# A change to a kernel

A Trainium2 kernel in Tile. Each change is traced through the code before it is run; then its result is given, and at the end why.

## The kernel

This version passes the check below.

~~~python
from contextlib import ExitStack
import concourse.bass as bass
import concourse.tile as tile
from concourse import mybir
from concourse._compat import with_exitstack
from concourse.masks import make_identity
F32 = mybir.dt.float32
BF16 = mybir.dt.bfloat16
I32 = mybir.dt.int32
AF = mybir.ActivationFunctionType
ALU = mybir.AluOpType
AX = mybir.AxisListType
PSUM = bass.MemoryType.PSUM
P = 128
N_HEAD = 16
HD = 16
STRIP = 32
PARTS = 128 // STRIP
GROUP = 4
NG = N_HEAD // GROUP
AUG = HD + 1
ROPE_BASE = 2500
LN_EPS = 1e-5
NEG = -1.0e30
CH = 512
TPC = CH // P
BLOCK = 16
QRING = 6
ORDERED = (
    mybir.EngineType.PE,
    mybir.EngineType.DVE,
    mybir.EngineType.Activation,
    mybir.EngineType.Pool,
)
MAGIC = 1.5 * 2.0**22
EXPONENT = 0x7F800000
NUDGE = 1.0 - 1.5 * 2.0**-23
@with_exitstack
def layer_kernel(
    ctx: ExitStack,
    tc: tile.TileContext,
    x: bass.AP,
    wq: bass.AP,
    bq: bass.AP,
    wk: bass.AP,
    bk: bass.AP,
    wv: bass.AP,
    bv: bass.AP,
    wo: bass.AP,
    bo: bass.AP,
    w_gate: bass.AP,
    w_up: bass.AP,
    w_down: bass.AP,
    rope: bass.AP,
    out: bass.AP,
):
    nc = tc.nc
    B, T, E = x.shape
    I = w_gate.shape[0]
    NT = T // P
    NC = T // CH
    KE = E // P
    KI = -(-I // P)
    IH = I // 2
    NBLK = E // P
    HEADS = N_HEAD // NBLK
    const = ctx.enter_context(tc.tile_pool(name="const", bufs=1))
    att = ctx.enter_context(tc.tile_pool(name="att", bufs=2))
    exps = ctx.enter_context(tc.tile_pool(name="exps", bufs=6))
    pre = ctx.enter_context(tc.tile_pool(name="pre", bufs=1))
    ffn = ctx.enter_context(tc.tile_pool(name="ffn", bufs=2))
    ps_s = ctx.enter_context(tc.tile_pool(name="ps_s", bufs=3, space=PSUM))
    ps_a = ctx.enter_context(tc.tile_pool(name="ps_a", bufs=1, space=PSUM))
    ps_m = ctx.enter_context(tc.tile_pool(name="ps_m", bufs=1, space=PSUM))
    ident = const.tile([P, P], F32, name="ident")
    make_identity(nc, ident)
    def triangle(name, sign):
        full = pre.tile([P, PARTS, P], F32, tag="xnT", name="tri")
        nc.gpsimd.memset(full, 0.0)
        for strip in range(PARTS):
            part = full[strip * STRIP : (strip + 1) * STRIP]
            nc.gpsimd.affine_select(
                out=part,
                in_=part,
                compare_op=ALU.is_ge,
                fill=NEG,
                base=0,
                pattern=[[-sign * STRIP, PARTS], [sign, P]],
                channel_multiplier=-sign,
            )
        t = const.tile([P, PARTS, P], BF16, name=name)
        nc.vector.tensor_copy(t, full)
        return t
    mask_q = triangle("mask_q", 1)
    mask_k = triangle("mask_k", -1)
    pick = const.tile([P, STRIP], BF16, name="pick")
    for strip in range(PARTS):
        rows = slice(strip * STRIP, (strip + 1) * STRIP)
        nc.vector.tensor_copy(pick[rows], ident[rows, rows])
    minus_half = const.tile([P, 1], F32, name="minus_half")
    nc.gpsimd.memset(minus_half, -0.5)
    mslots = []
    for n in range(2):
        t = const.tile([P, TPC, GROUP, STRIP], F32, name=f"mslots{n}")
        nc.gpsimd.memset(t, 0.0)
        mslots.append(t)
    qring = []
    for n in range(QRING):
        t = const.tile([P, CH], F32, name=f"qT{n}")
        nc.gpsimd.memset(t, 0.0)
        qring.append(t)
    bqk = const.tile([P, 2, NBLK], F32, name="bqk")
    brows = pre.tile([2 * NBLK, P], F32, tag="xn", name="brows", bufs=3)
    for i, vec in enumerate((bq, bk)):
        nc.scalar.dma_start(
            brows[i * NBLK : (i + 1) * NBLK], vec.rearrange("(n o) -> n o", n=NBLK)
        )
    bvb = const.tile([P, E], F32, name="bvb")
    bob = const.tile([P, E], F32, name="bob")
    nc.scalar.dma_start(bvb, bv.partition_broadcast(P))
    nc.scalar.dma_start(bob, bo.partition_broadcast(P))
    kTs, vs = {}, {}
    for c in range(NC):
        for blk in range(NBLK):
            v = const.tile([P, TPC * HEADS * AUG + HD], F32, name=f"v{c}_{blk}")
            vs[c, blk] = v
        for g in range(NG):
            kTs[c, g] = const.tile([P, CH], F32, name=f"kT{c}_{g}")
    wqkT = const.tile([P, KE, 2, E], F32, name="wqkT")
    wvT = const.tile([P, KE, E], F32, name="wvT")
    woT = const.tile([P, KE, E], F32, name="woT")
    wgT = const.tile([P, KE, I], F32, name="wgT")
    wuT = const.tile([P, KE, I], F32, name="wuT")
    wdT = const.tile([P, KI, E], F32, name="wdT")
    def small(cols, name):
        return ps_m.tile([P, CH], F32, tag="pm", name=name)[:, :cols]
    last = {}
    seen = 0
    def in_order():
        nonlocal seen
        made = nc.cur_bb.bb.instructions
        new = []
        for ins in reversed(made):
            if len(new) == len(made) - seen:
                break
            new.append(ins)
        for ins in reversed(new):
            if ins.engine not in ORDERED:
                continue
            if ins.engine in last:
                tc.add_manual_dep(
                    ins,
                    last[ins.engine],
                    mybir.DependencyInfo(
                        mybir.DependencyClass.NoSync, mybir.DependencyReason.DATA
                    ),
                    reason="order of tracing",
                )
            last[ins.engine] = ins.name
        seen = len(made)
    def deviation(pool, src):
        stats = pool.tile([P, 6], F32, tag="stats", name="stats")
        mv = pool.tile([P, 2], F32, tag="mv", name="mv")
        ve = pool.tile([P, 1], F32, tag="ve", name="ve")
        rstd = pool.tile([P, 1], F32, tag="rstd", name="rstd")
        nc.vector.bn_stats(stats, src)
        nc.vector.bn_aggr(mv, stats)
        nc.gpsimd.tensor_scalar(ve, mv[:, 1:2], LN_EPS, 1.0, ALU.add, ALU.mult)
        nc.gpsimd.tensor_tensor(rstd, ve, minus_half, ALU.pow)
        return mv, rstd
    def normed(dst, src, mv, rstd):
        nc.vector.tensor_scalar(dst, src, mv[:, 0:1], rstd, ALU.subtract, ALU.mult)
    def fp4(src, engine=nc.gpsimd, step_of=None):
        r, n = src.shape
        nb = n // BLOCK
        def blocks(t):
            return t.rearrange("p (n k) -> p n k", k=BLOCK)
        def spread(t):
            return t.unsqueeze(2).to_broadcast([r, nb, BLOCK])
        scale = ffn.tile([P, nb], F32, tag=f"scale{n}", name="scale")[:r]
        def scaled():
            inv = ffn.tile([P, nb], F32, tag=f"inv{n}", name="inv")[:r]
            nc.vector.tensor_reduce(
                scale, blocks(src), AX.X, ALU.max, apply_absolute_value=True
            )
            nc.vector.tensor_scalar(scale, scale, 1.0 / 6.0, 1e-12, ALU.mult, ALU.max)
            nc.vector.reciprocal(inv, scale)
            nc.gpsimd.tensor_scalar(inv, inv, NUDGE, 1.0, ALU.mult, ALU.mult)
            engine.tensor_tensor(blocks(src), blocks(src), spread(inv), ALU.mult)
        def rounded():
            if step_of:
                step = step_of("step")[:r, :n]
            else:
                step = ffn.tile([P, I], F32, tag="step", name="step", bufs=1)[:r, :n]
            nc.vector.tensor_scalar(
                step.bitcast(I32), src.bitcast(I32), EXPONENT, None, ALU.bitwise_and
            )
            nc.vector.tensor_scalar(step, step, 1.0, MAGIC, ALU.max, ALU.mult)
            engine.tensor_tensor(src, src, step, ALU.add)
            engine.tensor_tensor(src, src, step, ALU.subtract)
            engine.tensor_tensor(blocks(src), blocks(src), spread(scale), ALU.mult)
        return scaled, rounded
    def load_plain(w, tag, pool=pre, bufs=None):
        raw = pool.tile([P, KE, E], F32, tag=tag, name="wraw", bufs=bufs)
        nc.sync.dma_start(raw, w.rearrange("(r p) i -> p r i", p=P))
        return raw
    def transpose_plain(raw, put):
        pt = small(KE * E, "ptw").rearrange("p (k r o) -> p k r o", k=KE, r=KE)
        for k in range(KE):
            for r in range(KE):
                nc.tensor.transpose(pt[:, k, r, :], raw[:, r, k * P : (k + 1) * P], ident)
        put(pt.rearrange("p k r o -> p k (r o)"))
    def load_rounded(w, row, rows, col, cols, put):
        st = {}
        def load():
            raw = ffn.tile([P, E], F32, tag="xn", name="wr", bufs=2)[:rows, :cols]
            nc.sync.dma_start(raw, w[row : row + rows, col : col + cols])
            st["raw"] = raw
            st["scaled"], st["rounded"] = fp4(raw)
        def turn():
            pt = small(KE * P, "ptr").rearrange("p (k o) -> p k o", k=KE)
            for k in range(0, cols, P):
                n = min(P, cols - k)
                nc.tensor.transpose(
                    pt[:n, k // P, :rows], st["raw"][:, k : k + n], ident[:rows, :rows]
                )
            put(pt)
        return [
            (0, load),
            (3, lambda: st["scaled"]()),
            (2, lambda: st["rounded"]()),
            (4, turn),
        ]
    def weight_items():
        items = []
        for w, wT in ((w_gate, wgT), (w_up, wuT)):
            for row in range(0, I, P):
                rows = min(P, I - row)
                def put(pt, wT=wT, row=row, rows=rows):
                    nc.scalar.copy(wT[:, :, row : row + rows], pt[:, :, :rows])
                items.append(load_rounded(w, row, rows, 0, E, put))
        for row in range(0, E, P):
            for col in range(0, I, E):
                cols = min(E, I - col)
                def put(pt, row=row, col=col, cols=cols):
                    for k in range(0, cols, P):
                        n = min(P, cols - k)
                        nc.scalar.copy(
                            wdT[:n, (col + k) // P, row : row + P], pt[:n, k // P, :]
                        )
                items.append(load_rounded(w_down, row, P, col, cols, put))
        return items
    xnTs, qTs, maxima = {}, {}, {}
    groups = [(b, c, g) for b in range(B) for c in range(NC) for g in range(NG)]
    def norm_steps(b, c):
        st = {}
        def load(i):
            t = c * TPC + i
            if i == 0:
                xnTs[b, c] = pre.tile([P, KE, CH], F32, tag="xnT", name="xnT")
            st[i] = pre.tile([P, E], F32, tag="xn", name="xin", bufs=3)
            nc.sync.dma_start(st[i], x[b, t * P : (t + 1) * P, :])
        def spread(i):
            st[i] = st[i], *deviation(pre, st[i])
        def norm(i):
            st[i], *by = st[i]
            normed(st[i], st[i], *by)
        def turn(i):
            pt = small(KE * P, "ptx").rearrange("p (k o) -> p k o", k=KE)
            for k in range(KE):
                nc.tensor.transpose(pt[:, k, :], st[i][:, k * P : (k + 1) * P], ident)
            nc.scalar.copy(xnTs[b, c][:, :, i * P : (i + 1) * P], pt)
        steps = []
        for i in range(TPC + 3):
            for what, lag in ((turn, 3), (norm, 2), (spread, 1), (load, 0)):
                if 0 <= i - lag < TPC:
                    steps.append((1, lambda what=what, at=i - lag: what(at)))
        return steps
    def project_steps(b, c, blk):
        cols = slice(blk * P, (blk + 1) * P)
        st = {}
        def begin():
            if b == 0:
                nc.gpsimd.memset(vs[c, blk], 1.0)
                for g in range(2 * blk, 2 * blk + 2):
                    nc.gpsimd.memset(kTs[c, g], -1.0)
            st["cs"] = pre.tile([P, 2, CH], F32, tag="cs", name="cs")
            nc.sync.dma_start(
                st["cs"].rearrange("p s q -> p (s q)"),
                rope[:, c * 2 * CH : (c + 1) * 2 * CH],
            )
        def product(i):
            xnT = xnTs[b, c]
            pj = ps_s.tile([P, 2, CH], F32, tag="ps", name="pj")[:, 0, :]
            qb = pre.tile([P, CH], F32, tag="qb", name="qb")
            for k in range(KE):
                nc.tensor.matmul(
                    pj,
                    lhsT=wqkT[:, k, i, cols],
                    rhs=xnT[:, k, :],
                    start=(k == 0),
                    stop=(k == KE - 1),
                )
            nc.scalar.activation(qb, pj, AF.Identity, bias=bqk[:, i, blk : blk + 1])
            st["qb"] = qb
        def turned(i):
            t1 = pre.tile([P, CH], F32, tag="t1", name="t1", bufs=2)
            t2 = pre.tile([P, CH], F32, tag="t2", name="t2")
            nc.vector.stream_shuffle(t2, st["qb"], [n ^ (HD // 2) for n in range(32)])
            nc.gpsimd.tensor_tensor(t1, st["qb"], st["cs"][:, 0, :], ALU.mult)
            nc.gpsimd.tensor_tensor(t2, t2, st["cs"][:, 1, :], ALU.mult)
            nc.gpsimd.tensor_tensor(t1, t1, t2, ALU.add)
            st["turned"] = t1
        def laid_out(i):
            for g in range(2 * blk, 2 * blk + 2):
                if i == 0:
                    n = groups.index((b, c, g))
                    assert n < QRING or groups[n - QRING] in maxima
                    qTs[b, c, g] = qring[n % QRING]
                dst = kTs[c, g] if i else qTs[b, c, g]
                for s in range(GROUP):
                    at = HD * (GROUP * (g % 2) + s)
                    nc.sync.dma_start(
                        dst[STRIP * s : STRIP * s + HD], st["turned"][at : at + HD]
                    )
        def values():
            pv = small(CH, "pv").rearrange("p (i o) -> p i o", i=TPC)
            for i in range(TPC):
                for k in range(KE):
                    nc.tensor.matmul(
                        pv[:, i, :],
                        lhsT=xnTs[b, c][:, k, i * P : (i + 1) * P],
                        rhs=wvT[:, k, cols],
                        start=(k == 0),
                        stop=(k == KE - 1),
                    )
            nc.vector.tensor_tensor(
                vs[c, blk][:, : TPC * HEADS * AUG].rearrange(
                    "p (i h e) -> p i h e", i=TPC, e=AUG
                )[:, :, :, 1:],
                pv.rearrange("p i (h e) -> p i h e", e=HD),
                bvb[:, cols]
                .rearrange("p (h e) -> p h e", e=HD)
                .unsqueeze(1)
                .to_broadcast([P, TPC, HEADS, HD]),
                ALU.add,
            )
        return [
            (0, begin),
            (4, lambda: product(0)),
            (1.5, lambda: turned(0)),
            (4.5, lambda: laid_out(0)),
            (4, lambda: product(1)),
            (1.5, lambda: turned(1)),
            (4.5, lambda: laid_out(1)),
            (1, values),
        ]
    def strip(t, s, rows, *rest):
        return t[(slice(STRIP * s, STRIP * s + rows), *rest)]
    def masked(sc, d, col, mask):
        for u in range(PARTS):
            at = col + STRIP * u
            for h in range(2):
                nc.tensor.matmul(
                    sc[:, h, at : at + STRIP],
                    lhsT=strip(mask, 2 * d + h, STRIP, u),
                    rhs=strip(pick, 2 * d + h, STRIP),
                    start=False,
                    stop=(u == PARTS - 1),
                )
    half_used = 1
    def half_of(pair):
        nonlocal half_used
        half_used = pair.pop(pair.index(1 - half_used) if 1 - half_used in pair else 0)
        return half_used
    def max_steps(b, c, g):
        steps = []
        st = {}
        slots = mslots[g % 2]
        def one(i, kc, pair):
            qT = qTs[b, c, g]
            kT = kTs[kc, g]
            if kc == 0 and len(pair) == 2 and c:
                st["parts"] = att.tile([P, GROUP, NC], F32, tag="parts", name="parts", bufs=3)
            d = half_of(pair)
            heads = slice(2 * d, 2 * d + 2)
            cols = CH if kc < c else (i + 1) * P
            sc = ps_s.tile([P, 2, CH], F32, tag="ps", name="sc")
            for h in range(2):
                nc.tensor.matmul(
                    sc[:, h, :cols],
                    lhsT=strip(qT, 2 * d + h, HD, slice(i * P, (i + 1) * P)),
                    rhs=strip(kT, 2 * d + h, HD, slice(0, cols)),
                    start=True,
                    stop=(kc < c),
                )
            if kc == c:
                masked(sc, d, cols - P, mask_q)
            dst = st["parts"][:, heads, kc] if c else slots[:, i, heads, HD]
            nc.vector.tensor_reduce(dst, sc[:, :, :cols], AX.X, ALU.max)
            if c and kc == c and not pair:
                nc.vector.tensor_reduce(
                    slots[:, i, :, HD], st["parts"][:, :, : c + 1], AX.X, ALU.max
                )
        def turn():
            pt = small(CH, "ptm")
            nc.tensor.matmul(pt, lhsT=ident, rhs=qTs[b, c, g], start=True, stop=False)
            for i in range(TPC):
                nc.tensor.matmul(
                    pt[:, i * P : (i + 1) * P],
                    lhsT=slots[:, i].rearrange("p s d -> p (s d)"),
                    rhs=ident,
                    start=False,
                    stop=(i == TPC - 1),
                )
            qm = att.tile([P, CH], F32, tag="qm", name="qm", bufs=3)
            nc.scalar.copy(qm, pt)
            maxima[b, c, g] = qm
        for i in range(TPC):
            for kc in range(c + 1):
                pair = [0, 1]
                for _ in range(2):
                    steps.append(lambda i=i, kc=kc, pair=pair: one(i, kc, pair))
        return steps, turn
    rows = {}
    def value_steps(b, c, g):
        nk = TPC * (c + 1)
        st = {}
        def offset(j):
            return max(0, j - TPC * c) * P
        def score(j, pair):
            kT = kTs[j // TPC, g]
            qm = maxima[b, c, g]
            d = half_of(pair)
            off = offset(j)
            sc = ps_s.tile([P, 2, CH], F32, tag="ps", name="sx")
            ex = exps.tile([P, 2, CH], F32, tag="ex", name="ex")
            st[j, d] = ex
            jj = (j % TPC) * P
            for h in range(2):
                nc.tensor.matmul(
                    sc[:, h, off:],
                    lhsT=strip(kT, 2 * d + h, AUG, slice(jj, jj + P)),
                    rhs=strip(qm, 2 * d + h, AUG, slice(off, CH)),
                    start=True,
                    stop=(j < TPC * c),
                )
            if j >= TPC * c:
                masked(sc, d, off, mask_k)
            nc.scalar.activation(ex[:, :, off:], sc[:, :, off:], AF.Exp, scale=HD**-0.5)
        def weigh(j):
            if j == 0:
                st["av"] = ps_a.tile([P, CH], F32, tag="av", name="av")
            v = vs[j // TPC, g // 2]
            off = offset(j)
            for d in range(2):
                for h in range(2):
                    s = 2 * d + h
                    at = ((j % TPC) * HEADS + GROUP * (g % 2) + s) * AUG
                    nc.tensor.matmul(
                        st["av"][STRIP * s : STRIP * (s + 1), off:],
                        lhsT=v[:, at : at + STRIP],
                        rhs=st[j, d][:, h, off:],
                        start=(j == 0),
                        stop=(j == nk - 1),
                    )
        def close():
            st["avs"] = att.tile([P, CH], F32, tag="avs", name="avs", bufs=1)
            nc.scalar.copy(st["avs"], st["av"])
        def divide():
            pt = small(CH, "pty").rearrange("p (i s d) -> p i s d", i=TPC, s=GROUP)
            for i in range(TPC):
                nc.tensor.transpose(
                    pt[:, i].rearrange("p s d -> p (s d)"),
                    st["avs"][:, i * P : (i + 1) * P],
                    ident,
                )
            den = att.tile([P, TPC, GROUP, 1], F32, tag="den", name="den")
            nc.vector.reciprocal(den, pt[:, :, :, 0:1])
            if g == 0:
                rows[b, c] = att.tile([P, TPC, E], F32, tag="y", name="y")
            wide = GROUP * HD
            nc.vector.tensor_tensor(
                rows[b, c][:, :, g * wide : (g + 1) * wide].rearrange(
                    "p i (s d) -> p i s d", d=HD
                ),
                pt[:, :, :, 1:AUG],
                den.to_broadcast([P, TPC, GROUP, HD]),
                ALU.mult,
            )
        steps = []
        for j in range(nk):
            pair = [0, 1]
            for _ in range(2):
                steps.append((True, lambda j=j, pair=pair: score(j, pair)))
            if j:
                steps.append((False, lambda j=j: weigh(j - 1)))
        steps.append((False, lambda: weigh(nk - 1)))
        steps.append((False, close))
        return steps, divide
    def transposed(src, dst):
        n = src.shape[1]
        for k0 in range(0, n, CH):
            pt = small(CH, "pth").rearrange("p (k o) -> p k o", o=P)
            full = min(TPC, (n - k0) // P)
            rest = min(CH, n - k0) - full * P
            for k in range(full + (rest > 0)):
                m = P if k < full else rest
                at = k0 + k * P
                nc.tensor.transpose(pt[:m, k, :], src[:, at : at + m], ident)
            k1 = k0 // P
            nc.scalar.copy(dst[:, k1 : k1 + full, :], pt[:, :full, :])
            if rest:
                nc.scalar.copy(dst[:rest, k1 + full, :], pt[:rest, full, :])
    def ffn_steps(b, c, i, last=False):
        st = {}
        t = c * TPC + i
        own = None
        def token(slot, tag, bufs):
            nonlocal own
            if not last:
                return ffn.tile([P, E], F32, tag=tag, name=tag, bufs=bufs)
            if own is None:
                own = att.tile([P, TPC, E], F32, tag="own", name="own", bufs=TPC)
            return own[:, slot, :]
        def wide(tag):
            if not last:
                return ffn.tile([P, KI * P], F32, tag=tag, name=tag, bufs=1)
            return exps.tile([P, 2 * CH], F32, tag="ex", name=tag)[:, : KI * P]
        def load():
            st["x0"] = token(0, "x0", 1)
            nc.sync.dma_start(st["x0"], x[b, t * P : (t + 1) * P, :])
        def turn_attended():
            nc.gpsimd.tensor_tensor(st["x0"], st["x0"], bob, ALU.add)
            st["yT"] = token(1, "xT", 2).rearrange("p (k o) -> p k o", k=KE)
            transposed(rows[b, c][:, i, :], st["yT"])
        def attended():
            po = small(E, "po")
            for k in range(KE):
                nc.tensor.matmul(
                    po,
                    lhsT=st["yT"][:, k, :],
                    rhs=woT[:, k, :],
                    start=(k == 0),
                    stop=(k == KE - 1),
                )
            st["x1"] = token(2, "x1", 2)
            nc.vector.tensor_tensor(st["x1"], po, st["x0"], ALU.add)
            st["by"] = deviation(ffn, st["x1"])
        def scaled():
            st["xn"] = token(3, "xn", 2)
            normed(st["xn"], st["x1"], *st["by"])
            first, st["rounded"] = fp4(
                st["xn"], step_of=(lambda _: token(0, "x0", 1)) if last else None
            )
            first()
        def turn_normed():
            st["xrT"] = token(1, "xT", 2).rearrange("p (k o) -> p k o", k=KE)
            transposed(st["xn"], st["xrT"])
        def gated(wT, what):
            pg = ps_s.tile([P, 2, CH], F32, tag="ps", name="pg")
            for half in range(2):
                for k in range(KE):
                    nc.tensor.matmul(
                        pg[:, half, :IH],
                        lhsT=st["xrT"][:, k, :],
                        rhs=wT[:, k, half * IH : (half + 1) * IH],
                        start=(k == 0),
                        stop=(k == KE - 1),
                    )
            if what == "gate":
                st["h"] = wide("h")[:, :I].rearrange("p (a n) -> p a n", a=2)
                nc.scalar.activation(st["h"], pg[:, :, :IH], AF.Tanh, scale=0.5)
                nc.vector.scalar_tensor_tensor(
                    st["h"], st["h"], 1.0, pg[:, :, :IH], ALU.add, ALU.mult
                )
            else:
                nc.vector.scalar_tensor_tensor(
                    st["h"], pg[:, :, :IH], 0.5, st["h"], ALU.mult, ALU.mult
                )
        def scaled_gated():
            st["hf"] = st["h"].rearrange("p a n -> p (a n)")
            first, st["rounded"] = fp4(
                st["hf"], nc.vector if last else nc.gpsimd, wide if last else None
            )
            first()
        def turn_gated():
            st["hrT"] = wide("hrT").rearrange("p (k o) -> p k o", k=KI)
            transposed(st["hf"][:, :CH], st["hrT"])
        def turn_rest():
            transposed(st["hf"][:, CH:], st["hrT"][:, TPC:, :])
        def down():
            po = small(E, "pd")
            for k in range(KI):
                n = min(P, I - k * P)
                nc.tensor.matmul(
                    po,
                    lhsT=st["hrT"][:n, k, :],
                    rhs=wdT[:n, k, :],
                    start=(k == 0),
                    stop=(k == KI - 1),
                )
            nc.vector.tensor_tensor(st["x1"], po, st["x1"], ALU.add)
            nc.sync.dma_start(out[b, t * P : (t + 1) * P, :], st["x1"])
        return [
            (0, load),
            (3, turn_attended),
            (1.5, attended),
            (3, scaled),
            (2, lambda: st["rounded"]()),
            (4, turn_normed),
            (1.5, lambda: gated(wgT, "gate")),
            (2, lambda: gated(wuT, "up")),
            (2, scaled_gated),
            (3, lambda: st["rounded"]()),
            (6, turn_gated),
            (1, turn_rest),
            (1.5, down),
        ]
    order = [(b, c) for b in range(B) for c in range(NC)]
    slots = NG * len(order)
    def run(steps):
        for step in steps:
            step()
            in_order()
    def placed(steps, lo, hi):
        lags = [lag for lag, _ in steps]
        lags[0] = 0
        at, out = 0, []
        for lag, step in zip(lags, (step for _, step in steps)):
            at += lag
            out.append((lo + (hi - lo) * at / max(sum(lags), 1), step))
        return out
    def woven(ms, vs):
        ms = list(ms)
        count = sum(score for score, _ in vs)
        total, seen, out = len(ms), 0, []
        for score, step in vs:
            if not score:
                out.append([step])
                continue
            seen += 1
            n = len(ms) - (total - round(total * seen / count))
            out.append([step] + ms[:n])
            ms = ms[n:]
        out += [ms[n : n + 2] for n in range(0, len(ms), 2)]
        return [lambda fs=fs: [f() for f in fs] for fs in out]
    place = [0]
    for n in range(slots + 1):
        cost = 0.4 * (order[n // NG][1] + 1) if n < slots else 0
        if n:
            cost += 0.6 * (order[(n - 1) // NG][1] + 1)
        place.append(place[-1] + cost)
    main = []
    left, before, behind, divides, divided = [], [], [], [], []
    for n in range(slots + 1):
        now = []
        if n < slots:
            now, turn = max_steps(*order[n // NG], n % NG)
        late = 8 if n < slots else 0
        values = before[: len(before) - late]
        steps = woven(now[:4], behind) + left
        behind = before[len(before) - late :]
        rest = woven(now[4:], values)
        rest[3:3] = divides[n - 2 : n - 1] * (n > 1)
        steps += rest
        if n < slots:
            left = [turn]
            before, divide = value_steps(*order[n // NG], n % NG)
            divides.append(divide)
        else:
            steps.append(divides[-1])
        lo, hi = place[n : n + 2]
        for i, step in enumerate(steps):
            main.append((lo + (hi - lo) * i / len(steps), step))
            if step in divides:
                divided.append(main[-1][0])
    side = []
    done = 0.1
    for m in range(1, NBLK * len(order)):
        k, blk = divmod(m, NBLK)
        at, use = place[2 * m - 2], place[2 * m]
        lo = max(done, at + 0.3 * (place[2 * m - 1] - at))
        hi = use - 0.5
        if blk == 0:
            side += placed(norm_steps(*order[k]), done, lo)
        steps = project_steps(*order[k], blk)
        if order[k][1] == 0 and k:
            free = (place[2 * m - 1] + place[2 * m]) / 2
            side += placed(steps[:6], lo, free - 0.1)
            side += placed(steps[6:], free, free + 0.2)
        else:
            side += placed(steps, lo, hi)
        done = hi
    items = weight_items()
    share = 8.0 / (len(items) + 1)
    for i, steps in enumerate(items):
        side += placed(steps, i * share, (i + 1.9) * share)
    raw_o = []
    side.append((0.2, lambda: raw_o.append(load_plain(wo, "y", att))))
    side.append(
        (1.0, lambda: transpose_plain(raw_o[0], lambda pt: nc.scalar.copy(woT, pt)))
    )
    ready = [divided[NG * k + NG - 1] + 0.01 for k in range(len(order) - 1)]
    ready[0] = max(ready[0], 8.2)
    end = place[slots]
    at = 0
    for k in range(len(order) - 1):
        lo = max(at, ready[k])
        last_k = NC - 1 if k < NC - 1 else len(order) - 1
        until = ready[last_k] if k < NC - 1 else end
        at = lo + (until - lo) / (last_k - k)
        if NG * k + 10 < slots:
            at = min(at, lo + (place[NG * k + 10] - lo) / 0.85)
        share = (at - lo) / TPC
        for i in range(TPC):
            side += placed(
                ffn_steps(*order[k], i), lo + i * share, lo + (i + 1.25) * share
            )
    rest = [step for _, step in norm_steps(*order[0])]
    run([rest[0]])
    raw_q = load_plain(wq, "t1", bufs=2)
    run(rest[1:3])
    steps = [step for _, step in project_steps(*order[0], 0)]
    raw_k = load_plain(wk, "qb")
    run([steps[0]])
    raw_v = load_plain(wv, "t2")
    transpose_plain(raw_q, lambda pt: nc.scalar.copy(wqkT[:, :, 0, :], pt))
    pt = small(2 * NBLK, "ptb")
    nc.tensor.transpose(pt, brows, ident[: 2 * NBLK, : 2 * NBLK])
    nc.scalar.copy(bqk.rearrange("p a b -> p (a b)"), pt)
    run(rest[3:])
    transpose_plain(raw_k, lambda pt: nc.scalar.copy(wqkT[:, :, 1, :], pt))
    run([steps[1]])
    transpose_plain(raw_v, lambda pt: nc.scalar.copy(wvT, pt))
    run(steps[2:])
    run(step for _, step in sorted(main + side, key=lambda at: at[0]))
    tail = []
    at = [0, 0, 1.5, 5.5, 8, 11, 12, 14.5, 17.3, 20, 26.7, 27.2, 28.2]
    for i in range(TPC):
        for n, (_, step) in enumerate(ffn_steps(*order[-1], i, True)):
            tail.append((at[n] + i * (3.5 if n < 6 else 9.5), step))
    run(step for _, step in sorted(tail, key=lambda at: at[0]))
def rope_table(t):
    import numpy as np
    half = HD // 2
    theta = np.float32(ROPE_BASE) ** (
        np.float32(-2.0) * np.arange(half, dtype=np.float32) / np.float32(HD)
    )
    theta = np.concatenate([theta, theta]).astype(np.float32)
    angle = np.arange(1, t + 1, dtype=np.float32)[:, None] * theta[None, :]
    sign = np.where(np.arange(HD) < half, -1.0, 1.0).astype(np.float32)
    both = np.stack([np.cos(angle), np.sin(angle) * sign], axis=1).astype(np.float32)
    both = both.reshape(t // CH, CH, 2, HD).transpose(3, 0, 2, 1).reshape(HD, -1)
    return np.ascontiguousarray(np.tile(both, (P // HD, 1)))
_INS = [
    "L0_attn_x",
    "L0_attn_Wq",
    "L0_attn_bq",
    "L0_attn_Wk",
    "L0_attn_bk",
    "L0_attn_Wv",
    "L0_attn_bv",
    "L0_attn_Wo",
    "L0_attn_bo",
    "L0_ffn_w_gate",
    "L0_ffn_w_up",
    "L0_ffn_w_down",
]
def kernel(**inputs):
    import numpy as _np
    import concourse.bacc as _bacc
    import concourse.tile as _tile
    from concourse import mybir as _mybir
    from concourse.bass_utils import run_bass_kernel_spmd as _run
    nc = _bacc.Bacc("TRN2", target_bir_lowering=False, num_devices=1)
    given = {name: _np.ascontiguousarray(inputs[name]) for name in _INS}
    shape = given["L0_attn_x"].shape
    given["rope"] = rope_table(shape[1])
    arrays, args = {}, []
    for name, a in given.items():
        arrays[f"in_{name}_dram"] = a
        args.append(
            nc.dram_tensor(
                f"in_{name}_dram", a.shape, _mybir.dt.from_np(a.dtype), kind="ExternalInput"
            ).ap()
        )
    args.append(
        nc.dram_tensor("out_0_dram", shape, _mybir.dt.float32, kind="ExternalOutput").ap()
    )
    with _tile.TileContext(nc) as tc:
        layer_kernel(tc, *args)
    r = _run(nc, [arrays], core_ids=[0])
    return r.results[0]["out_0_dram"]
~~~

## The check

Each version is built for the chip and then run in the instruction-level simulator with its race detector on. The run must end, and the outputs must be finite and agree with the reference within bounds. A version can fail by a data race, a semaphore race, a deadlock, NaN or inf, wrong values, a read of memory that it has not written, or a refusal by the build. The simulator fills memory that was never written with NaN and refuses most reads of bytes that still belong to an earlier tile. Tile gives a tile its slot at its first write; tiles of one tag take their slots in the order in which the code first writes them, while other ready work may be reordered; a deadlock over slots is found when the kernel is built. The race detector takes semaphore waits and drains, with what follows from them, as order. Queue order serves between TensorE's matmuls and transposes, except in the row-tile case below; on another engine it does not order a compute instruction's write after an earlier compute instruction's read, whatever the distance. It also counts as data races, when nothing orders them, two engines on one PSUM bank and 32-partition quadrant, reads included; two matmuls from different row tiles of one tiling mode into one bank and quadrant; and two Pool instructions in which different Q7 cores both read or both write the same 16 partitions, the cores being counted from each operand's start partition. A wait on an engine's compute instruction covers its earlier compute instructions. Most reads of SBUF or PSUM bytes last written under another tensor's name are refused, padding included.

## Change 1, to the kernel above

~~~diff
--- before.py
+++ after.py
@@ -383,6 +383,7 @@
             if kc == 0 and len(pair) == 2 and c:
                 st["parts"] = att.tile([P, GROUP, NC], F32, tag="parts", name="parts", bufs=3)
             d = half_of(pair)
+            last = kc == c and not pair
             heads = slice(2 * d, 2 * d + 2)
             cols = CH if kc < c else (i + 1) * P
             sc = ps_s.tile([P, 2, CH], F32, tag="ps", name="sc")
@@ -394,14 +395,16 @@
                     start=True,
                     stop=(kc < c),
                 )
-            if kc == c:
-                masked(sc, d, cols - P, mask_q)
-            dst = st["parts"][:, heads, kc] if c else slots[:, i, heads, HD]
-            nc.vector.tensor_reduce(dst, sc[:, :, :cols], AX.X, ALU.max)
-            if c and kc == c and not pair:
-                nc.vector.tensor_reduce(
-                    slots[:, i, :, HD], st["parts"][:, :, : c + 1], AX.X, ALU.max
-                )
+            def then():
+                if kc == c:
+                    masked(sc, d, cols - P, mask_q)
+                dst = st["parts"][:, heads, kc] if c else slots[:, i, heads, HD]
+                nc.vector.tensor_reduce(dst, sc[:, :, :cols], AX.X, ALU.max)
+                if c and last:
+                    nc.vector.tensor_reduce(
+                        slots[:, i, :, HD], st["parts"][:, :, : c + 1], AX.X, ALU.max
+                    )
+            return then
         def turn():
             pt = small(CH, "ptm")
             nc.tensor.matmul(pt, lhsT=ident, rhs=qTs[b, c, g], start=True, stop=False)
@@ -445,9 +448,13 @@
                     start=True,
                     stop=(j < TPC * c),
                 )
-            if j >= TPC * c:
-                masked(sc, d, off, mask_k)
-            nc.scalar.activation(ex[:, :, off:], sc[:, :, off:], AF.Exp, scale=HD**-0.5)
+            def then():
+                if j >= TPC * c:
+                    masked(sc, d, off, mask_k)
+                nc.scalar.activation(
+                    ex[:, :, off:], sc[:, :, off:], AF.Exp, scale=HD**-0.5
+                )
+            return then
         def weigh(j):
             if j == 0:
                 st["av"] = ps_a.tile([P, CH], F32, tag="av", name="av")
@@ -641,10 +648,15 @@
                 continue
             seen += 1
             n = len(ms) - (total - round(total * seen / count))
-            out.append([step] + ms[:n])
+            out.append([step] + ms[:1][:n])
+            out += [ms[m : min(m + 2, n)] for m in range(1, n, 2)]
             ms = ms[n:]
         out += [ms[n : n + 2] for n in range(0, len(ms), 2)]
-        return [lambda fs=fs: [f() for f in fs] for fs in out]
+        def abreast(firsts):
+            for then in [first() for first in firsts]:
+                if then:
+                    then()
+        return [lambda firsts=firsts: abreast(firsts) for firsts in out]
     place = [0]
     for n in range(slots + 1):
         cost = 0.4 * (order[n // NG][1] + 1) if n < slots else 0
~~~

### Trace

1. The diff, hunk by hunk.
- Hunk 1: `one` gains a local `last = kc == c and not pair`, computed right after `half_of(pair)`. No memory is touched.
- Hunk 2: the mask matmuls into `sc` (tag `ps`, 3 slots of 2 banks) and the reduces into `parts` (3 slots) or `mslots` move into a closure `then`.
- Hunk 3: in `score`, the `mask_k` matmuls into `sx` (tag `ps`) and the Exp into `ex` (tag `ex`, 6 slots) move into a closure.
- Hunk 4: `woven` regroups its steps, and `abreast` issues all first halves of a group before the closures. This alters the order on PE, DVE and ACT, which `in_order` pins with NoSync edges.

2. `last`. The name is local to `one` and shadows the outer dict only there; `in_order` keeps its own view. `half_of` pops before the test. For pair `[0, 1]` the first call leaves one entry, so `last` is False; the second leaves none, so `last` is True when `kc == c`. Does deferral let the final reduce fire early? With both calls in one group, a late `not pair` would be true in both closures, and the first would read two unwritten heads of `parts`. The captured value prevents this: closure 1 reduces two heads, closure 2 reduces the other two and then `st["parts"][:, :, : c + 1]`.

3. Grouping by hand. `[step] + ms[:1][:n]` parses as `[step] + (ms[:1][:n])`: one max step if n ≥ 1, else none. n is the rounded target minus the steps already taken, so it is never negative.
- n = 0: `[score]`; `range(1, 0, 2)` is empty.
- n = 1: `[score, m0]`.
- n = 2: `[score, m0]`, `ms[1:2]`.
- n = 4: `[score, m0]`, `ms[1:3]`, `ms[3:4]`.

Every step appears once, in the old order, and `ms = ms[n:]` drops exactly those. With `count` 0 (slot 0, `behind` empty) no score step exists, so no division happens; pairs come from the last line. No group exceeds two steps.

4. Late read of `st["parts"]`. The closure looks the tile up when it runs. Can a group hold the last step of tile i followed by the first of tile i+1, which rebinds `st["parts"]`? Then closure 1 would write and read the new tile, whose earlier columns are unwritten. Groups at risk are `ms[1:3]` for n ≥ 3, and leftover pairs; rebinding needs c ≥ 1.
- After all scores `seen == count`, so every max step is taken and no leftover exists, unless `count` is 0, which is slot 0 with c = 0.
- `woven(now[:4], behind)`: nk = 4(c'+1) for the previous group c'. The list ends `s,s,w` three times backwards plus `w, close`. The last 8 are: `s,s,w,s,s,w,w,close`, which holds 4 scores. total 4, count 4, so n = 1 each. At the final slot `late` is 0 for the split, but `behind` comes from the previous trip, and `now` is empty, so n = 0.
- `woven(now[4:], values)`: total = 8(c+1) − 4; count = 2·nk − 4 = 8(c'+1) − 4. Same chunk: ratio 1, n = 1. From c' = 0 to c = 1: 12/4, so round gives 3, 6, 9, 12 and n = 3 each. From c' = 1 to c = 2: 20/12, n is 1 or 2. From c' = 2 to 3: 28/20, n ≤ 2. A new batch (c = 0): n ≤ 1.

The case n = 3 needs to be run.

5. Case c' = 0, c = 1, slot 4 (and the same slot of later batches). It requires NC ≥ 2; the shape is not printed, but `free`, `last_k` and the `parts` code presuppose several chunks. `now` has 16 steps; index = 4i + 2kc + r. `now[4:]` starts at index 4.
- Score 1: `[s, 4]`, `[5, 6]`. Step 4 is (i=1, kc=0, first) and allocates `parts`; 5 is (1,0,second), 6 is (1,1,first). One tile throughout.
- Score 2: `[s, 7]`, `[8, 9]`. Step 7 is the last of i=1; its closure runs inside its own group, before 8 rebinds. 8 allocates, 9 is (2,0,second); both closures want the new tile.
- Score 3: `[s, 10]`, `[11, 12]`. Step 11 is (i=2, kc=1, second), `last` True. Step 12 is (i=3, kc=0, first): `kc == 0 and len(pair) == 2 and c` holds, so `st["parts"] = att.tile(...)` is rebound. `abreast` evaluates `[first() for first in firsts]` fully before any closure.

So closure 11 executes `dst = st["parts"][:, heads, kc]` on tile i=3's fresh `parts`, writing two heads of column 1. It then executes `tensor_reduce(slots[:, i, :, HD], st["parts"][:, :, : c + 1], ...)`, reading 4 heads × columns 0..1 of that tile. Six of those eight entries have had no write under this tile: column 0 is written only by closure 12 and step 13, afterwards.

6. Checking the counts of step 4. For c' = 0, nk = 4. Steps: j=0 `s,s`; j=1..3 `s,s,w` each; then `w, close`: 2 + 9 + 2 = 13. `values = before[:5]` = `s,s,s,s,w`, count 4. `behind` = `s,s,w,s,s,w,w,close`, 8 entries. total = 12; n at seen 1: 12 − (12 − 3) = 3; seen 2: 9 − (12 − 6) = 3; seen 3: 6 − (12 − 9) = 3; seen 4: 3. The group `[11, 12]` is `ms[1:3]` at seen 3, with `ms` starting at index 10. The inserted `rest[3:3]` divide falls between groups and splits none. The finding stands.

7. What those bytes hold. Slot 4 is the first with c ≥ 1, so the `parts` tiles are allocated at steps 0, 4, 8, 12. With `bufs=3` the fourth tile reuses a slot, released by tile 0 or 1 after their final reduces; tile 2 was last read by nothing beyond its writes. The unwritten entries still belong to an earlier `parts` tile. Its first write, by closure 11, gives the tile the slot, and the following read covers bytes last written under the earlier tile, which the simulator refuses. All instructions are DVE and tracked by Tile, so this is no ordering question; it occurs on every schedule.

8. PSUM slots, which the build would judge earlier. A group holds at most two `ps` tiles before their readers are issued; three slots exist. Every earlier `ps` tile's readers were traced in earlier steps (`product`, `gated` and earlier groups consume their own tile). The third slot may be busy, and the second tile only waits for an earlier reader on ACT or DVE, which never waits on later PE work. No cycle forms.

9. `ex` slots. A group holds one score, and the order of scores and `weigh` is unchanged, so live `ex` tiles stay at four or so of six. `weigh` finds `st[j, d]` written, as the Exp is traced within the score's group.

10. PE neighbours. Score matmuls of two tiles now stand together, then the masks. Each tile has its own banks, head h has its own bank, and each mask uses strip `2 * d + h`, the same row tile as the score in that bank. `start=True` of one tile clears bits only in its own bank, as the Trainium skill's page "PSUM — Partial Sum Buffer" states, so the other tile's open group survives. `turn`, `weigh`, `close` return None, skipped by `if then`.

11. Weighing. No space growth, no new operand, no slot cycle, so the build should succeed. The certain fault is step 5: the final reduce for i=2 in slot 4 reads entries of a freshly rebound `parts` that still hold an earlier tile's data. Wrong maxima would follow only later. The forecast is a refused read.

Verdict before the run: it reads memory that it has not written, or goes out of bounds (chance of passing: 4 in 100).

### Result

The version read memory that it had not written, or went out of bounds.

~~~text
RuntimeError: Attempt to read data for sbuf tensor parts_1645 (id: 210) accessed memory that's potentially conflicting with
  - parts_1376 (line 384, id: 185)
~~~

## Trying a fix

Step 5 found it: in slot 4 closure 11 looks up `st["parts"]` after step 12 rebound it. `parts_1645` (id 210) is likely that fresh tile; `parts_1376` (id 185, line 384) the earlier holder of its bytes. Each closure must keep the tile current at its own call.

~~~diff
--- before.py
+++ after.py
@@ -385,4 +385,5 @@
             d = half_of(pair)
             last = kc == c and not pair
+            parts = st.get("parts")
             heads = slice(2 * d, 2 * d + 2)
             cols = CH if kc < c else (i + 1) * P
@@ -399,9 +400,9 @@
                 if kc == c:
                     masked(sc, d, cols - P, mask_q)
-                dst = st["parts"][:, heads, kc] if c else slots[:, i, heads, HD]
+                dst = parts[:, heads, kc] if c else slots[:, i, heads, HD]
                 nc.vector.tensor_reduce(dst, sc[:, :, :cols], AX.X, ALU.max)
                 if c and last:
                     nc.vector.tensor_reduce(
-                        slots[:, i, :, HD], st["parts"][:, :, : c + 1], AX.X, ALU.max
+                        slots[:, i, :, HD], parts[:, :, : c + 1], AX.X, ALU.max
                     )
             return then
~~~

Closure 11 now writes and reduces tile i=2's `parts`, complete by then, and closure 12 makes the first write of the next tile. With c = 0 the name is None and unused. No tile or instruction is added; `sc`, `sx` and `ex` were already locals. The regrouped steps still open at most two of three `ps` slots. What remains is a fault of the new order that the first refusal hid; the traced order shows none. Chance of passing: 92 in 100.

The patched version passed the check.

The run confirms the repair and the regrouped order for the check; the patched version was not run on a chip. Reading `parts` as captured when `one` is called cures the fault and gives up none of the grouping and adds no order. The `sc`, `sx` and `ex` tiles were already held in locals, so the code shows no other place to mend. The hunks were tested only together.

## Why change 1 failed

The deciding rule is the check's refusal of a read of bytes last written under another tensor's name; `then` broke it by its late lookup of `st["parts"]`. Before the change, `one` ran its reduces before the next step could rebind that name.

On a chip, i = 2 would mix the earlier tile's stale entries, probably of other query rows, into its maxima. The code divides that shift out through `den`, so harm needs Exp to overflow or underflow (not run).

The trace in hindsight. Step 5 decided it, and its grouping and six-of-eight count recompute correctly. One detail in step 10 is false: "`turn`, `weigh`, `close` return None, skipped by `if then`". `turn` is appended through `left` and never passes through `abreast`; only `weigh` and `close` do. Step 5 assumed NC ≥ 2 from an unprinted shape; a `parts` tile in the message confirms it. Step 7's "released by tile 0 or 1" was a guess at the allocator; the message confirms an earlier `parts` tile but not which. The patched version keeps the same grouping and passed, which settles steps 8 to 10 for the check: no slot cycle and no bank conflict. Step 4's "unless `count` is 0, which is slot 0 with c = 0" is incomplete: at slot 1 `behind` is still empty, so `woven(now[:4], behind)` has count 0 there too; c is 0 there as well, so nothing follows from it. Step 4 also takes `behind` to be "for the previous group c'"; it holds the tail of the group before that one, since `behind` is set one trip after `before`. Its last 8 entries have the same form for every group, so the count of n = 1 stands wherever neither `behind` nor `now` is empty. The trace named no second fault, and the run showed none.

To carry over. When part of a step is moved into a closure that runs after a neighbouring step's first half, list every shared name the closure looks up late, such as `st["parts"]`. Run the grouping by hand to see whether a step that rebinds the name lands in the same group, before the closure runs.
